# A change to a kernel

A Trainium2 kernel in raw Bass. Each change is traced through the code before it is run; then its result is given, and at the end why.

## The inputs

From the reference program:

~~~python
kernel_name = 'mk_seq_postln_d2_jaxref_r4_633cd6'
~~~

The reference program's inputs, by name, type and shape:

~~~text
L0_attn_x: float32 [4, 1024, 256]
L0_attn_A: float32 [16]
L0_attn_W_b: float32 [16, 256]
L0_attn_b_b: float32 [16]
L0_attn_W_c: float32 [256, 16]
L0_attn_b_c: float32 [256]
L0_attn_D: float32 [256]
L0_attn_W_t: float32 [1, 256]
L0_attn_b_t: float32 [1]
L0_attn_W_o: float32 [256, 256]
L0_attn_b_o: float32 [256]
L0_ffn_Wg: float32 [256, 8]
L0_ffn_W1: float32 [8, 256, 512]
L0_ffn_b1: float32 [8, 512]
L0_ffn_W2: float32 [8, 512, 256]
L0_ffn_b2: float32 [8, 256]
L1_attn_ln_w: float32 [256]
L1_attn_ln_b: float32 [256]
L1_attn_W_qkv: float32 [256, 768]
L1_attn_b_qkv: float32 [768]
L1_attn_W_proj: float32 [256, 256]
L1_attn_b_proj: float32 [256]
L1_ffn_w_gate: float32 [704, 256]
L1_ffn_w_up: float32 [704, 256]
L1_ffn_w_down: float32 [256, 704]
~~~

## The kernel

This version passes the check below. Parts that the changes do not touch are left out, as marked.

~~~python
from contextlib import ExitStack
import numpy as np
import concourse.bass as bass
from concourse import mybir
F32 = mybir.dt.float32
F32R = mybir.dt.float32r
U32 = mybir.dt.uint32
ALU = mybir.AluOpType
ACT = mybir.ActivationFunctionType
AX = mybir.AxisListType
P = 128
B, S, D = 4, 1024, 256
N = 16
TT = S // P
DC = D // P
HALF = 512
# ... lines 17 to 20 left out
HEADS, DH = 16, 16
NP = HEADS // 2
NB = 4
CH = P // DH
KT = S // P
STACK = 3 * DH
MROWS = STACK + 2
ROW = 64
# ... lines 29 to 31 left out
I = 704
IH = I // 2
BLK = 16
IC = (I + P - 1) // P
WP = 88
WT = I // WP
# ... lines 38 to 53 left out
        self.sem, self.per, self.seen = sem, per, 0
    def inc(self, ins, times=1, by=1):
        ins.then_inc(self.sem, by)
        self.seen += times * by
    def wait(self, eng, b, n, ahead=0):
        eng.wait_ge(self.sem, b * self.per + (ahead * self.per + n))
class Count:
    def __init__(self, sem):
        self.sem, self.seen = sem, 0
    def inc(self, ins, by=1):
        ins.then_inc(self.sem, by)
        self.seen += by
    def wait(self, eng, n):
        eng.wait_ge(self.sem, n)
def transformer(nc, xT, state_cols, WtT, WbT, Wc4, WoT, Dv, bo, sel, Wg, W1, b1, W2, b2, rev,
                lnw_d, lnb_d, Wqkv, bqkv_d, Wproj, bproj, w_gate, w_up, w_down, ident_d, out):
    ctx = ExitStack()
    with ctx:
        def sb(name, shape, dt=F32):
            return ctx.enter_context(nc.sbuf_tensor(name, shape, dt))
        def sem(name):
            return ctx.enter_context(nc.semaphore(name))
        ident = sb("ident", [P, P])
        Gm = sb("Gm", [P, DC, DW])
        Hz = sb("Hz", [P, B, DW])
        wg_sb = sb("wg_sb", [P, DC, E])
        b1_sb = sb("b1_sb", [P, E * HC])
        rev_sb = sb("rev_sb", [P, TT, E])
        lnw = sb("lnw", [P, DC])
        lnb = sb("lnb", [P, DC])
        wqkv = sb("wqkv", [P, DC, 3 * D])
# ... lines 85 to 92 stand in the diff
        st = sb("st", [P, TT, 6])
        mv = sb("mv", [P, TT, 2])
        stl = sb("stl", [P, TT, 6])
        mvl = sb("mvl", [P, TT, 2])
        ve = sb("ve", [P, 2, TT])
        lnv = sb("lnv", [P, 2, TT])
        y0 = sb("y0", [P, 2, TT])
        yt = sb("yt", [P, 2, TT])
        rstd = sb("rstd", [P, 2, TT])
        rt = sb("rt", [P, 6, T2, E])
        r1 = sb("r1", [P, 8, T2])
        rsA = sb("rsA", [P, T2])
        nmA = sb("nmA", [P, T2])
        wgc = sb("wgc", [P, DC, E])
        nmr = sb("nmr", [P, 2, TT])
        vl = sb("vl", [P, TT])
# ... lines 109 to 144 left out
        Qs = sb("Qs", [P, NB, S], F32R)
# ... lines 146 to 174 left out
        W1h, W1l = ([Qs[:, g + k, :].rearrange("p (c n) -> p c n", c=DC) for k in range(2)] for g in (0, 2))
# ... lines 176 to 180 left out
        lowhot = [entry(v, P) for v in (OTf[:, 0:2 * S], OTf[:, 2 * S:], Vf[:, 0:2 * S], Vf[:, 2 * S:])]
        highhot = [entry(v[:, 0:2 * TT * COLS], COLS) for v in (
            Khf, XT[:, :, :].rearrange("p c s -> p (c s)"), X[:, :, :].rearrange("p t d -> p (t d)"), Qhf)]
        GT = XT[:, 0, 0:HALF].rearrange("p (c o n) -> p c o n", c=DC, o=DC)
        HmT = XT[:, 1, 0:D].rearrange("p (o n) -> p o n", o=DC)
        Hm = XT[:, 1, D:2 * D]
        XN = Vf[:, 2 * S:4 * S].rearrange("p (t d) -> p t d", t=TT)
        Xin = XT[:, :, :].rearrange("p c s -> p (c s)").rearrange("p (t d) -> p t d", t=TT)
        Y1, Y2 = (v.rearrange("p (t d) -> p t d", t=TT) for v in (Qhf, Khf))
        R, ZN = Y1, Y2
        OP = OTf.rearrange("p (u n) -> p u n", u=NP)
        Ql = [OT[:, 3, :], Ql1[:, :]]
        Kl = [OT[:, 2, :], Kl1[:, :]]
        ON = [Pb[:, k, 0, 0:D] for k in range(2)]
        MT = XT
# ... lines 196 to 201 stand in the diff
        qmx = sb("qmx", [P, TT * D // BLK])
        qsc = sb("qsc", [P, TT * D // BLK])
        qin = sb("qin", [P, TT * D // BLK])
        PS = ctx.enter_context(nc.psum_tensor("PS", [P, 8, HALF], F32))
        def h_dram(name, shape):
            return nc.dram_tensor(name, shape, F32, kind="Internal").ap()
        x_mid = h_dram("x_mid", [B * S, D])
        y_slot = h_dram("y_slot", [TILES * ST, D])
        s_const = sem("s_const")
        s_pro = sem("s_pro")
        s_proA = sem("s_proA")
        s_scan = sem("s_scan")
        s_proT = sem("s_proT")
        s_wq = sem("s_wq")
        s_wld = [sem(f"s_wld{w}") for w in range(3)]
        s_late = sem("s_late")
# ... lines 218 to 223 stand in the diff
        SLOTS = NP * UN + NP
# ... lines 225 to 231 stand in the diff
            op=TT // 2, on=TT, mp=TT, mt=TT, pr=TT, rr=TT,
            xq=2, zq=2 + TT, am=2 + TT, xr=2, px=8, xm=2, xp=2, gup=TT, sg=TT, hh=TT, hq=TT, htp=TT, htv=TT, dp=TT, dr=TT,
            outd=16, ahead=0, chain=0,
        )
        F = {k: Flow(sem("f_" + k), v) for k, v in flows.items()}
        CHAIN, AHEAD = 92, 13
        F["ahead"].per = AHEAD
        F["chain"].per = CHAIN
        C = {k: Count(sem("c_" + k)) for k in (
            "l0", "ve", "rs", "nm", "xn", "lc", "rd", "df", "ee", "mk", "rk", "ah", "lw", "lh", "ix", "py", "mid0", "mid1",
            "tab", "b1", "w1a", "w1b", "w2a", "w2b", "xa", "xb", "xc", "b2a", "b2b", "wgs", "wgc", "gt", "gte", "gw", "hm", "ht", "hte", "hw",
            "tp", "te", "tl", "wh", "wl", "hp", "hr", "yp", "ye", "sta", "stb")}
        def unit_slot(n):
            return n + (1 + max(0, n - UN - LATER) // UN if n >= UN + SOON else 0)
        def turn_slot(p):
# ... lines 247 to 250 left out
            return (4, 5, 6, 0, 1, 2)[i % 6] if i < UN else 4 + (i - UN) % 3
        def value_bank(t):
            return (7, 3)[t % 2]
        def slot_free(i):
            before = [k for k in range(max(0, i - 8), i) if slot_bank(k) == slot_bank(i)]
            return before[-1] + 1 if before else 0
        halves = (range(0, TT // 2), range(TT // 2, TT))
        block = ctx.enter_context(nc.Block())
        wt_sb = Vf[:, 0:64].rearrange("p (c n) -> p c n", c=DC)
        wb_sb = Vf[:, 64:128].rearrange("p (c n) -> p c n", c=DC)
        wc_sb = Vf[:, 128:192].rearrange("p (c n) -> p c n", c=DC)
        wo_sb = Vf[:, 192:192 + 2 * D].rearrange("p (c n) -> p c n", c=DC)
        cols = sb("cols", [P, 7])
        bo_sb = sb("bo_sb", [1, D])
        sel_sb = sb("sel_sb", [1, 32])
        WN = [Khf[0:WP, :].rearrange("p (t k) -> p t k", t=WT),
# ... lines 267 to 278 stand in the diff
        N_CONST, N_LATE = 16 * 10, 16 * 8
        N_TURNS = (4, 8, len(turns))
        w_tile = [12 + n for n in range(4)] + [22 + n for n in range(4)] + [32 + n for n in range(6)]
        @block.sync
        def _(sp):
            def load(dst, src, done=s_const):
                sp.dma_start(dst, src).then_inc(done, 16)
            load(wt_sb, WtT.rearrange("(c p) n -> p c n", p=P))
            load(wb_sb, WbT.rearrange("(c p) n -> p c n", p=P))
            load(wc_sb, Wc4.rearrange("(c p) n -> p c n", p=P))
            load(wo_sb, WoT.rearrange("(c p) n -> p c n", p=P))
            load(cols[:, 0:4], state_cols)
            load(cols[:, 4:6], Dv)
            load(bo_sb[:, :], bo)
            load(sel_sb[:, :], sel)
            load(ident[:, :], ident_d)
# ... lines 295 to 305 left out
            def load_ffn(w, src):
                sp.dma_start(WN[w], src.rearrange("(t p) k -> p t k", p=WP if w < 2 else P)).then_inc(s_wld[w], 16)
            for b in range(B):
                sp.wait_ge(C["xn"].sem, TT * (b + 1))
                C[f"mid{b % 2}"].inc(sp.dma_start(x_mid[b * S:(b + 1) * S, :].rearrange("(t p) d -> p t d", p=P), Xa[b % 2]), by=16)
            sp.wait_ge(C["tab"].sem, 1)
            def load_w1(k):
                e = sp.value_load(tab[0:1, k:k + 1], min_val=0, max_val=E - 1)
                if k >= 2:
                    sp.wait_ge(C["wl"].sem, k - 1)
# ... lines 316 to 347 left out
            sp.wait_ge(s_wev, len(turns))
# ... lines 349 to 352 left out
            for b in range(B):
                def stack(p):
# ... lines 355 to 359 left out
                    for dst, high, parts in ((Qs, Qh, (0, 1, 0)), (Ks, Kh, (0, 0, 1))):
                        low = Ql if dst is Qs else Kl
                        if p == 0:
                            F["qkv"].wait(sp, b, 2 if dst is Qs else 4)
                        for a in range(1 if p == 0 and dst is Ks else 2):
# ... lines 365 to 367 left out
                            for row, part in enumerate(parts):
                                at = ROW * a + row * DH
                                F[f"stk{k}"].inc(sp.dma_start(dst[at:at + DH, k, :].bitcast(F32), lo if part else hi), by=16)
                def maxima_row(p):
# ... lines 372 to 374 left out
                    for a in range(2):
                        r, at = ROW * a + STACK, 2 * a * TT
                        F["mrow"].inc(sp.dma_start(
                            Qs[r:r + 2, p % NB, :].rearrange("o (t q) -> o t q", t=TT).bitcast(F32),
                            MR[at:at + 2 * TT, p % 2, :].bitcast(F32)), by=16)
# ... lines 380 to 389 left out
        def _(pool):
# ... lines 391 to 401 left out
            for k in range(TILES):
                if k >= 3:
                    pool.wait_ge(C["tp"].sem, k - 2)
                for a in range(SA):
                    C[("xa", "xb", "xc")[k % 3]].inc(pool.indirect_dma_start(
# ... lines 407 to 409 left out
            pool.wait_ge(C["py"].sem, 1)
# ... lines 411 to 415 left out
            def gathers(groups):
                for g in groups:
                    for t in (2 * g, 2 * g + 1):
                        for k, dst in enumerate((Y1, Y2)):
                            F[f"gat{g}"].inc(pool.indirect_dma_start(
                                dst[:, t, :], None, y_slot[:, :], bass.IndirectOffsetOnAxis(posb[:, k, t:t + 1], 0)), by=16)
            def residual(b, ahead):
                F["xw"].wait(pool, b, TT, ahead)
                F["xn"].inc(pool.tensor_copy(X[:, :, :], XN))
            def first_keys(b, ahead):
                F["qkv"].wait(pool, b, 4, ahead)
                for row, part in enumerate((Kh[DH:2 * DH, 0, :].bitcast(F32), Kh[DH:2 * DH, 0, :].bitcast(F32), Kl[0][DH:2 * DH, :].bitcast(F32))):
                    at = ROW + row * DH
                    F["kst"].inc(pool.dma_start(Ks[at:at + DH, 0, :].bitcast(F32), part), by=16)
            def value_ones(b, ahead):
                F["xn"].wait(pool, b, 1, ahead)
                F["vm"].inc(pool.memset(V[:, :, :, DH:32], 1.0))
            def sequence(b, more):
# ... lines 434 to 449 left out
                for k in range(2):
# ... lines 451 to 455 left out
                    F["px"].inc(pool.tensor_tensor(xq[k], xq[k], XM[k], ALU.subtract))
# ... lines 457 to 463 left out
                F["xa"].wait(pool, b, TT - 2 + TT // 2)
                F["xd"].wait(pool, b, 2 + TT // 2)
# ... lines 466 to 481 left out
        def _(act):
# ... lines 483 to 485 left out
            C["gte"].inc(act.activation(XT[:, 0, 0:HALF], PS[:, 4, :], ACT.Copy))
# ... lines 487 to 493 left out
            C["hte"].inc(act.activation(XT[:, 1, 0:D], PS[:, 6, 0:D], ACT.Copy))
# ... lines 495 to 502 left out
            def normalise(h):
                b, q = h // 2, h // 2 % 2
                act.wait_ge(C["ve"].sem, h + 1)
                C["rs"].inc(act.activation(lnv[:, 0, 0:4], ve[:, 0, 0:4], ACT.Ln))
                act.wait_ge(C["rs"].sem, 2 * h + 1)
                C["rs"].inc(act.activation(y0[:, 0, 0:4], lnv[:, 0, 0:4], ACT.Exp, scale=-0.5))
                act.wait_ge(C["nm"].sem, h + 1)
                if b >= 2 and h % 2 == 0:
                    C[f"mid{q}"].wait(act, 16 * (b // 2))
                for t in range(4):
                    C["xn"].inc(act.activation(Xa[q][:, 4 * (h % 2) + t, :], PS[:, 4 * (h % 2) + t, 0:D], ACT.Identity,
# ... lines 514 to 526 left out
            def first_high(k):
# ... lines 528 to 530 left out
                C["wh"].inc(act.activation(W1h[k % 2], W1t[k % 2], ACT.Copy))
# ... lines 532 to 535 left out
            for k in range(TILES):
# ... lines 537 to 546 left out
                if k in w_tile:
                    n = w_tile.index(k)
                    _, dst, rows, width = turns[n]
                    act.wait_ge(s_wtr, n + 1)
                    act.activation(dst, PS[0:rows, 1, 0:width], ACT.Copy).then_inc(s_wev, 1)
            def ahead_root(b, ahead):
                F["ve"].wait(act, b, 1, ahead)
                F["rs"].inc(act.activation(lnv[:, :, :], ve[:, :, :], ACT.Ln))
                F["rs"].wait(act, b, 1, ahead)
                F["rs"].inc(act.activation(y0[:, :, :], lnv[:, :, :], ACT.Exp, scale=-0.5))
            def next_rows(b, ahead, rows):
                F["nm"].wait(act, b, 1, ahead)
                for t in rows:
                    F["zn"].inc(act.activation(ZN[:, t, :], R[:, t, :], ACT.Identity, scale=rstd[:, 1, t:t + 1], bias=nmr[:, 1, t:t + 1]))
            def next_residual(rows):
                for t in rows:
                    F["xw"].inc(act.activation(XN[:, t, :], R[:, t, :], ACT.Identity, scale=rstd[:, 0, t:t + 1], bias=nmr[:, 0, t:t + 1]))
            def turned(b, ahead):
                for u in range(4):
                    c, th = u // 2, u % 2
                    F["trp"].wait(act, b, u + 1, ahead)
                    F["xt"].inc(act.activation(XT[:, c, th * HALF:(th + 1) * HALF], PS[:, u, :], ACT.Identity,
                                               scale=lnw[:, c:c + 1], bias=lnb[:, c:c + 1]))
            def qk_evac(b, ahead, units):
                for u in units:
                    F["qkp"].wait(act, b, u + 1, ahead)
                    c, w, th = u // 4, (u % 4) // 2, u % 2
                    dst = (Kh if w else Qh)[:, c, th * HALF:(th + 1) * HALF]
                    F["qka"].inc(act.activation(dst, PS[:, u % 4, :], ACT.Identity,
                                                bias=bqkv[:, w * DC + c:w * DC + c + 1]))
            def sequence(b, more):
# ... lines 578 to 580 left out
                def late_root(i):
                    F["vel"].wait(act, b, i + 1)
                    F["rsl"].inc(act.activation(ll[:, :], vl[:, :], ACT.Ln))
                    F["rsl"].wait(act, b, 2 * i + 1)
                    F["rsl"].inc(act.activation(yl[:, :], ll[:, :], ACT.Exp, scale=-0.5))
                def late_rows(i, rows):
                    F["nml"].wait(act, b, i + 1)
                    for t in rows:
                        F["xa"].inc(act.activation((OB if i else X)[:, t, :], R2[:, t, :], ACT.Identity, scale=rl[:, t:t + 1], bias=nl[:, t:t + 1]))
                qk_evac(b, 0, range(4, 8))
                for t in range(TT):
                    F["vp"].wait(act, b, t + 1)
                    if t == TT // 2:
                        F["xn"].wait(act, b, 1)
# ... lines 595 to 603 left out
                            F["ex"].inc(act.activation(Pb[:, kt % 2, 2 * qh:2 * qh + 2, :],
                                                       PS[:, 2 * qh:2 * qh + 2, :], ACT.Exp, scale=0.25))
                            if kt == 0 and p > 0 and qh == 0:
                                evac_o(p - 1)
                evac_o(NP - 1)
                if more:
                    ahead_root(b, 1)
                for n in range(TT):
                    F["mp"].wait(act, b, n + 1)
                    for c in range(DC):
                        ins = act.activation(MT[:, c, n * P:(n + 1) * P], PS[:, 4 + n % 2, c * P:(c + 1) * P],
                                             ACT.Identity, bias=bqkv[:, 2 * DC + c:2 * DC + c + 1])
                    F["mt"].inc(ins)
                late_root(0)
                late_rows(0, range(2, TT))
                def x_evac(k):
# ... lines 620 to 626 stand in the diff
                    F["zq"].wait(act, b, k + 1)
                    F["am"].inc(act.activation(m, z, ACT.Abs, scale=1.0 / FINE))
                def silu(t):
                    F["gup"].wait(act, b, t + 1)
                    if t:
                        F["hh"].wait(act, b, t)
                    F["sg"].inc(act.activation(SGb.rearrange("p (a n) -> p a n", a=2), PS[:, 0:2, 0:IH], ACT.Silu))
                def h_evac(t):
# ... lines 635 to 641 stand in the diff
                    act.activation(HT[:, 0:4, :], PS[:, 4, :].rearrange("p (c n) -> p c n", c=4), ACT.Copy)
                    act.activation(HT[:, 4, :], PS[:, 5, 0:P], ACT.Copy)
                    F["htv"].inc(act.activation(HT[0:I - 5 * P, 5, :], PS[0:I - 5 * P, 5, P:2 * P], ACT.Copy))
                w = 2 * D
                magnitude(0, XQ[:, 0:w], XW[:, 0:w])
                x_evac(0)
                act.preload_act_table_set("silu_and_others")
                magnitude(1, XQ[:, w:2 * w], XW[:, 0:w])
                silu(0)
                x_evac(1)
                for k in range(2):
                    F["px"].wait(act, b, k + 1)
                    F["xm"].inc(act.activation(XM[k], XQ[:, (2 + k) * w:(3 + k) * w], ACT.Abs))
                for t in range(TT):
                    magnitude(2 + t, qm_h, qn_h)
                    if t:
# ... lines 658 to 660 left out
                    else:
                        act.preload_act_table_set("natural_log_exp_and_others")
                        if more:
                            F["xw"].wait(act, b, TT, 1)
# ... lines 665 to 682 left out
            F["xw"].wait(act, 0, TT)
# ... lines 684 to 688 left out
        def _(pe):
# ... lines 690 to 704 left out
            for m, w in enumerate((wt_sb, wb_sb)):
# ... lines 706 to 729 left out
            def state_out(h):
# ... lines 731 to 733 left out
                for q in range(4):
                    if h >= 2:
                        pe.wait_ge(C["xn"].sem, 4 * (h - 2) + q + 1)
# ... lines 737 to 744 left out
            def ranks(g):
                h = 4 + 2 * g
                pe.wait_ge(C["mk"].sem, g + 1)
                pe.wait_ge(C["xn"].sem, 4 * h + 2)
# ... lines 749 to 767 left out
            def x_turn(k):
                pe.wait_ge(C[("xa", "xb", "xc")[k % 3]].sem, 16 * SA * (k // 3 + 1))
# ... lines 770 to 775 left out
            def first_layer(k):
                pe.wait_ge(C["tl"].sem, k + 1)
                pe.wait_ge(C["wl"].sem, k + 1)
                for hc in range(HC):
                    if k >= 2:
                        pe.wait_ge(C["hr"].sem, HC * (k - 2) + hc // 2 * 2 + 2)
                    for c in range(DC):
                        for q, (w, x) in enumerate(((W1h, XTh), (W1h, XTl), (W1l, XTh))):
# ... lines 784 to 790 left out
                if k >= 2:
                    pe.wait_ge(C["ye"].sem, k - 1)
                for a in range(SA):
                    for hc in range(HC):
                        ins = pe.matmul(PS[:, 6 + k % 2, a * D:(a + 1) * D], HTm[k % 2][:, hc, a * P:(a + 1) * P],
                                        W2t[k % 2][:, hc, :], start=(hc == 0), stop=(hc == HC - 1))
                    C["yp"].inc(ins)
            x_turn(0)
            for k in range(TILES):
                first_layer(k)
                if k + 1 < TILES:
                    x_turn(k + 1)
                if k:
                    second_layer(k - 1)
                if k in w_tile:
                    n = w_tile.index(k)
# ... lines 807 to 812 stand in the diff
            second_layer(TILES - 1)
            pe.wait_ge(s_one, 1 + 16 * 2 * NB)
            def turn(b, ahead):
                for u in range(4):
                    c, th = u // 2, u % 2
                    for q in range(4):
                        t = 4 * th + q
                        if c == 0:
                            F["zn"].wait(pe, b, t + 1, ahead)
                        ins = pe.transpose(PS[:, u, q * P:(q + 1) * P], ZN[:, t, c * P:(c + 1) * P], ident[:, :])
                    F["trp"].inc(ins)
            def qk_unit(b, ahead, u):
                c, w, th = u // 4, (u % 4) // 2, u % 2
                if u >= 4:
                    F["qkv"].wait(pe, b, u - 3, ahead)
                for kc in range(DC):
                    if w:
                        tokens = XT[:, kc, th * HALF:(th + 1) * HALF].rearrange("p (i q) -> p i q", q=P)
                    else:
                        tokens = XT[:, kc, :].rearrange("p (h i c q) -> p h c i q", h=2, i=2, c=2, q=P)[:, th, :, :, :]
# ... lines 833 to 837 left out
            def sequence(b, more):
                for u in range(4, 8):
                    qk_unit(b, 0, u)
                def values(t):
# ... lines 842 to 844 left out
                    for kc in range(DC):
                        ins = pe.matmul(PS[:, value_bank(t), 0:D], XT[:, kc, t * P:(t + 1) * P], wqkv[:, kc, 2 * D:3 * D],
                                        start=(kc == 0), stop=(kc == DC - 1))
                    F["vp"].inc(ins)
                def score_max(n):
# ... lines 850 to 858 left out
                    rows = slice(ROW * a, ROW * a + STACK)
                    F["slp"].inc(pe.matmul(PS[:, slot_bank(i), :], Qs[rows, p % NB, t * P:(t + 1) * P],
# ... lines 861 to 877 left out
                def transposed_scores(p, kt, qh):
# ... lines 879 to 881 left out
                    for a in (1, 0):
                        rows = slice(ROW * a, ROW * a + MROWS)
                        ins = pe.matmul(PS[:, 2 * qh + a, :], Ks[rows, p % NB, kt * P:(kt + 1) * P],
                                        Qs[rows, p % NB, qh * HALF:(qh + 1) * HALF], start=True, stop=True)
# ... lines 886 to 898 left out
                def keep_warm(n, a=0):
                    for k in range(n):
                        at = ROW * ((a + k) % 2)
                        pe.matmul(PS[:, 3 if at else 7, :], Qs[at:at + STACK, 0, 0:P], Ks[at:at + STACK, 0, 0:HALF], start=True, stop=True)
                def fill(n):
                    for _ in range(n):
                        pe.matmul(PS[:, 7, :], Qs[0:STACK, 0, 0:P], Ks[0:STACK, 0, 0:HALF], start=True, stop=True)
# ... lines 906 to 923 left out
                F["vm"].wait(pe, b, 1)
# ... lines 925 to 977 left out
                        ins = pe.transpose(PS[:, 4 + n % 2, c * P:(c + 1) * P], ON[n % 2][:, c * P:(c + 1) * P], ident[:, :])
                    F["mp"].inc(ins)
                    if n:
                        project(n - 1)
                project(TT - 1)
                for _ in range(36):
                    pe.matmul(PS[:, 3, 0:P], ident[:, :], ident[:, :], start=True, stop=True)
                XQv = XQ.rearrange("p (t d) -> p t d", t=TT)
                def x_tile_turn(t, bank, at):
                    if t < 4:
                        F["xq"].wait(pe, b, t // 2 + 1)
                    else:
                        F["xp"].wait(pe, b, t // 2 - 1)
                    for c in range(DC):
                        ins = pe.transpose(PS[:, bank, at + c * P:at + (c + 1) * P], XQv[:, t, c * P:(c + 1) * P], ident[:, :])
                    return ins
# ... lines 994 to 1008 stand in the diff
                    if t >= 2:
                        F["dr"].wait(pe, b, t - 1)
                    for c in range(IC):
                        k = min(P, I - c * P)
                        ins = pe.matmul(PS[:, 6 + t % 2, 0:D], HT[0:k, c, :], wdT[0:k, c, :],
                                        start=(c == 0), stop=(c == IC - 1))
                    F["dp"].inc(ins)
                x_tile_turn(0, 4, 0)
                F["trp"].inc(x_tile_turn(1, 4, D))
                gate_up(0)
                F["trp"].inc(x_tile_turn(2, 5, 0))
                for t in range(TT):
                    if t + 1 < TT:
                        gate_up(t + 1)
                    elif more:
                        F["hh"].wait(pe, b, TT)
                        turn(b, 1)
                    if t:
                        down(t - 1)
                    if more and t == TT - 1:
# ... lines 1029 to 1038 stand in the diff
                    if t + 3 < TT:
                        ins = x_tile_turn(t + 3, 5, D)
                    F["htp"].inc(ins)
                if more:
                    qk_unit(b, 1, 1)
                down(TT - 1)
                if more:
                    for u in (2, 3):
                        qk_unit(b, 1, u)
            turn(0, 0)
            F["xt"].wait(pe, 0, 4)
            for u in range(4):
                qk_unit(0, 0, u)
            for b in range(B - 1):
                sequence(b, True)
            sequence(B - 1, False)
        @block.vector
        def _(dve):
# ... lines 1057 to 1082 left out
            pro(dve.tensor_tensor(below[:, :], below[:, :], ident[:, :], ALU.subtract))
# ... lines 1084 to 1095 left out
            def norm(h):
# ... lines 1097 to 1103 left out
                C["ve"].inc(dve.tensor_scalar(ve[:, 0, 0:4], mv[:, 0:4, 1], LN_EPS, None, ALU.add))
                C["lc"].inc(dve.tensor_copy(rt[:, 0, 4 * (h % 4):4 * (h % 4) + 4, :], PS[:, 4 * (h % 2):4 * (h % 2) + 4, D:DW]))
                dve.wait_ge(C["rs"].sem, 2 * h + 2)
                r = rsA[:, 4 * (h % 4):4 * (h % 4) + 4]
                pro(dve.tensor_tensor(yt[:, 0, 0:4], y0[:, 0, 0:4], y0[:, 0, 0:4], ALU.mult))
                pro(dve.tensor_tensor(yt[:, 0, 0:4], yt[:, 0, 0:4], ve[:, 0, 0:4], ALU.mult))
                pro(dve.tensor_scalar(yt[:, 0, 0:4], yt[:, 0, 0:4], -0.5, 1.5, ALU.mult, ALU.add))
                pro(dve.tensor_tensor(r, yt[:, 0, 0:4], y0[:, 0, 0:4], ALU.mult))
                C["nm"].inc(dve.scalar_tensor_tensor(nmA[:, 4 * (h % 4):4 * (h % 4) + 4], mv[:, 0:4, 0], -1.0, r, ALU.mult, ALU.mult))
# ... lines 1113 to 1117 left out
            def choose(g):
# ... lines 1119 to 1130 left out
                pro(dve.tensor_tensor(one(4), one(1), one(0), ALU.subtract))
                C["df"].inc(dve.tensor_tensor(one(4), one(4), rsA[:, :], ALU.mult))
            def place(g):
# ... lines 1134 to 1141 left out
                bb = slice(2 * g, 2 * g + 2)
# ... lines 1143 to 1151 left out
            def weights(g):
                dve.wait_ge(C["ee"].sem, g + 1)
                bb = slice(2 * g, 2 * g + 2)
# ... lines 1155 to 1191 left out
            pro(dve.tensor_tensor(shift[:, :], upto[:, :], tiles_of[:, :], ALU.subtract))
# ... lines 1193 to 1203 left out
            dve.sem_inc(C["py"].sem, 1)
# ... lines 1205 to 1216 left out
            pro(dve.tensor_tensor(hot[:, :, 1:E - 1], past[:, :, 0:E - 2], past[:, :, 1:E - 1], ALU.subtract))
# ... lines 1218 to 1221 left out
            for e in range(E):
                dst = tmp1 if e else b1t
                pro(dve.tensor_tensor(dst[:, :, :], hot[:, :, e].unsqueeze(2).to_broadcast([P, TILES, HC]),
# ... lines 1225 to 1228 left out
            def quant(src, parts, n, dst, xn, m):
                nb = n // BLK
                v3 = lambda t: t.rearrange("p (k w) -> p k w", w=BLK)
                bc = lambda t: t[0:parts, 0:nb].unsqueeze(2).to_broadcast([parts, nb, BLK])
                yield dve.tensor_reduce(qmx[0:parts, 0:nb], v3(src), AX.X, ALU.max, apply_absolute_value=True)
                yield dve.tensor_scalar(qsc[0:parts, 0:nb], qmx[0:parts, 0:nb], 1.0 / 6.0, 1e-12, ALU.mult, ALU.max)
                yield dve.tensor_scalar(qmx[0:parts, 0:nb], qsc[0:parts, 0:nb], 1.0 + 2.0 ** -22, None, ALU.mult)
                yield dve.reciprocal(qin[0:parts, 0:nb], qmx[0:parts, 0:nb])
                yield dve.tensor_tensor(v3(xn), v3(src), bc(qin), ALU.mult)
                yield dve.tensor_scalar(m.bitcast(U32), xn.bitcast(U32), 0x7FFFFFFF, None, ALU.bitwise_and)
                yield dve.tensor_scalar(m, m, 1.0, STEP, ALU.max, ALU.mult)
                yield dve.tensor_tensor(xn, xn, m, ALU.add)
                yield dve.tensor_tensor(xn, xn, m, ALU.subtract)
                yield dve.tensor_tensor(v3(dst), v3(xn), bc(qsc), ALU.mult)
            def block_scales(src, parts, n, sl, link):
                link(dve.tensor_reduce(qmx[0:parts, sl], src.rearrange("p (k w) -> p k w", w=BLK), AX.X, ALU.max, apply_absolute_value=True))
                link(dve.tensor_scalar(qsc[0:parts, sl], qmx[0:parts, sl], 1.0 / 6.0, 1e-12, ALU.mult, ALU.max))
                link(dve.reciprocal(qin[0:parts, sl], qsc[0:parts, sl]))
            def round_blocks(b, k, src, n, sl, dst, z, m, link, meanwhile, between=lambda: None, room=lambda: None):
                v3 = lambda t: t.rearrange("p (k w) -> p k w", w=BLK)
                bc = lambda t: t[:, sl].unsqueeze(2).to_broadcast([P, n // BLK, BLK])
                F["zq"].inc(dve.scalar_tensor_tensor(v3(z), v3(src), UNDER, bc(qin), ALU.mult, ALU.mult))
                meanwhile()
                F["am"].wait(dve, b, k + 1)
                link(dve.scalar_tensor_tensor(z, m, FLOOR, z, ALU.max, ALU.add))
                between()
                link(dve.scalar_tensor_tensor(z, m, FLOOR, z, ALU.max, ALU.subtract))
                room()
                return dve.scalar_tensor_tensor(v3(dst), v3(z), -1.0 / FINE, bc(qsc), ALU.mult, ALU.mult)
            def weight_quant():
                for w in range(3):
                    dve.wait_ge(s_wld[w], 16)
                    parts, n = (WP, WT * D) if w < 2 else (P, DC * I)
                    flat = WN[w].rearrange("p t k -> p (t k)")
                    for h in range(2):
                        sl = flat[:, h * n // 2:(h + 1) * n // 2]
                        for ins in quant(sl, parts, n // 2, sl, WQ1[0:parts, 0:n // 2], WQ2[0:parts, 0:n // 2]):
                            pro(ins)
                            yield
                    dve.sem_inc(s_wqn, 1)
            def first_low(k):
                dve.wait_ge(C["wh"].sem, k + 1)
                C["wl"].inc(dve.tensor_tensor(W1l[k % 2], W1t[k % 2], W1h[k % 2].bitcast(F32), ALU.subtract))
            def x_low(k):
                dve.wait_ge(C["te"].sem, k + 1)
                C["tl"].inc(dve.tensor_tensor(XTl[k % 2], PS[:, 0, :].rearrange("p (c n) -> p c n", c=DC),
                                              XTh[k % 2].bitcast(F32), ALU.subtract))
            first_low(0)
            x_low(0)
            first_low(1)
            x_low(1)
            later = weight_quant()
# ... lines 1281 to 1286 stand in the diff
                next(later, None)
                dve.wait_ge(C["yp"].sem, SA * (k + 1))
                dve.wait_ge(C["b2a" if k % 2 == 0 else "b2b"].sem, 16 * (k // 2 + 1))
                if k >= 2:
                    dve.wait_ge(C["sta" if k % 2 == 0 else "stb"].sem, 16 * (k // 2))
                C["ye"].inc(dve.tensor_tensor(Ym[k % 2], PS[:, 6 + k % 2, :].rearrange("p (a d) -> p a d", a=SA),
                                              b2t[k % 2].unsqueeze(1).to_broadcast([P, SA, D]), ALU.add))
            dve.wait_ge(s_wev, len(turns))
            dve.sem_inc(s_room, 1)
            def row_statistics(src, rows, link):
                for t in rows:
                    ins = dve.bn_stats(st[:, t, :], src[:, t, :])
                link(ins)
                for t in rows:
                    ins = dve.bn_aggr(mv[:, t, :], st[:, t, :])
                link(ins)
            def combine(b, ahead, link, rows):
# ... lines 1304 to 1312 left out
                row_statistics(R, rows, link)
            def linked(b, flow, count, ahead=0):
                def link(ins):
# ... lines 1316 to 1318 left out
                return link
            def ahead_variance(link):
                link(dve.tensor_scalar(ve[:, 1, :], mv[:, :, 1], 1.0 + LN_EPS, LN_EPS * LN_EPS, ALU.mult, ALU.add))
                F["ve"].inc(dve.tensor_scalar(ve[:, 0, :], mv[:, :, 1], LN_EPS, None, ALU.add))
            def ahead_norm(b, ahead, link):
                F["rs"].wait(dve, b, 2, ahead)
                link(dve.tensor_tensor(yt[:, :, :], y0[:, :, :], y0[:, :, :], ALU.mult))
                link(dve.tensor_tensor(yt[:, :, :], yt[:, :, :], ve[:, :, :], ALU.mult))
                link(dve.tensor_scalar(yt[:, :, :], yt[:, :, :], -0.5, 1.5, ALU.mult, ALU.add))
                link(dve.tensor_tensor(rstd[:, :, :], yt[:, :, :], y0[:, :, :], ALU.mult))
                F["nm"].inc(dve.scalar_tensor_tensor(nmr[:, :, :], mv[:, :, 0].unsqueeze(1).to_broadcast([P, 2, TT]), -1.0,
                                                     rstd[:, :, :], ALU.mult, ALU.mult))
            def qk_low(b, ahead, units):
                for u in units:
# ... lines 1333 to 1335 left out
                    sl = slice(th * HALF, (th + 1) * HALF)
                    F["qkv"].inc(dve.scalar_tensor_tensor(lo[c][:, sl], PS[:, u % 4, :], bqkv[:, w * DC + c:w * DC + c + 1],
                                                          hi[:, c, sl].bitcast(F32), ALU.add, ALU.subtract))
                    F["qkv"].wait(dve, b, u + 1, ahead)
            def sequence(b, more):
                links = [0]
                link = linked(b, "chain", links)
# ... lines 1343 to 1347 left out
                def late_norm(i, last, own, ahead_units=((), ())):
                    link(last)
                    for t in range(TT):
                        ins = dve.bn_aggr(mvl[:, t, :], stl[:, t, :])
                    link(ins)
                    F["vel"].inc(dve.tensor_scalar(vl[:, :], mvl[:, :, 1], LN_EPS, None, ALU.add))
                    qk_low(b, 1, ahead_units[0])
                    F["rsl"].wait(dve, b, 2 * i + 2)
                    if i:
                        F["xa"].wait(dve, b, TT - 2)
                    link(dve.tensor_tensor(tl[:, :], yl[:, :], yl[:, :], ALU.mult))
                    link(dve.tensor_tensor(tl[:, :], tl[:, :], vl[:, :], ALU.mult))
                    link(dve.tensor_scalar(tl[:, :], tl[:, :], -0.5, 1.5, ALU.mult, ALU.add))
                    link(dve.tensor_tensor(rl[:, :], tl[:, :], yl[:, :], ALU.mult))
                    F["nml"].inc(dve.scalar_tensor_tensor(nl[:, :], mvl[:, :, 0], -1.0, rl[:, :], ALU.mult, ALU.mult))
                    qk_low(b, 1, ahead_units[1])
                    for t in range(own):
                        F["xd"].inc(dve.tensor_scalar((OB if i else X)[:, t, :], R2[:, t, :], mvl[:, t, 0:1], rl[:, t:t + 1],
                                                      ALU.subtract, ALU.mult))
# ... lines 1367 to 1374 left out
                def negated_maxima(p):
                    F["sld"].wait(dve, b, unit_slot(UN * (p + 1) - 1) + 1)
                    link(dve.tensor_reduce(NM[:, :, :], MX[:, p % 2, :, :, :], AX.X, ALU.max, negate=True))
                    link(dve.tensor_copy(NMs[:, :, 0, :], NM[:, :, :]))
                    F["nms"].inc(dve.tensor_tensor(NMs[:, :, 1, :], NM[:, :, :], NMs[:, :, 0, :].bitcast(F32), ALU.subtract))
# ... lines 1380 to 1394 left out
                F["xn"].wait(dve, b, 1)
                for t in range(TT):
                    ins = dve.scalar_tensor_tensor(X[:, t, :], X[:, t, :], 2.0, bproj_sb[:, :], ALU.mult, ALU.add)
                F["x2"].inc(ins)
# ... lines 1399 to 1402 left out
                def proj_add(n):
                    F["pr"].wait(dve, b, n + 1)
                    if n == 0:
                        F["x2"].wait(dve, b, 1)
# ... lines 1407 to 1410 left out
                for n in range(TT):
# ... lines 1412 to 1416 left out
                    link(dve.reciprocal(rc[:, qh, :], heads[:, :, qh, DH]))
# ... lines 1418 to 1434 left out
                b_of = lambda g: slice(g * nb, (g + 1) * nb)
                def quant_x(g, meanwhile):
                    if g:
                        F["xa"].wait(dve, b, 2 * g)
                        F["xq"].wait(dve, b, g)
                    else:
                        F["xd"].wait(dve, b, 2)
                    block_scales(x_of(g), P, w, b_of(g), link)
                    F["xq"].inc(round_blocks(b, g, x_of(g), w, b_of(g), XQ[:, g * w:(g + 1) * w], XW[:, 0:w], XQ[:, g * w:(g + 1) * w],
                                             link, meanwhile))
                def maxima_x(g):
                    F["xa"].wait(dve, b, 2 * g)
                    link(dve.tensor_reduce(qmx[:, b_of(g)], x_of(g).rearrange("p (k w) -> p k w", w=BLK), AX.X, ALU.max,
                                           apply_absolute_value=True))
                def scales_x(g):
# ... lines 1450 to 1458 stand in the diff
                    F["hh"].inc(dve.tensor_tensor(Hb.rearrange("p (a n) -> p a n", a=2), PS[:, 2:4, 0:IH],
                                                  SGb.rearrange("p (a n) -> p a n", a=2), ALU.mult))
                    F["hh"].wait(dve, b, t + 1)
                    h_b = slice(0, I // BLK)
                    block_scales(Hb, P, I, h_b, link)
                    def meanwhile():
                        if t >= 2:
# ... lines 1466 to 1475 stand in the diff
                late_statistics("dr", TT - 3)
                late_statistics("dr", TT - 2)
                if more:
                    F["htp"].wait(dve, b, TT)
                    qk_low(b, 1, (0, 1))
                ffn_add(TT - 1)
                late_norm(1, late_statistics("dr", TT - 1), TT // 2, ((2,), (3,)) if more else ((), ()))
                assert links[0] == CHAIN, links
                assert not more or steps[0] == AHEAD, steps
            first = [0]
            step = linked(0, "ahead", first)
            for g in range(TT // 2):
                combine(0, 0, step, (2 * g, 2 * g + 1))
            ahead_variance(step)
            ahead_norm(0, 0, step)
            F["nm"].wait(dve, 0, 1)
            for t in range(TT):
                F["xw"].inc(dve.tensor_scalar(XN[:, t, :], R[:, t, :], rstd[:, 0, t:t + 1], nmr[:, 0, t:t + 1], ALU.mult, ALU.add))
# ... lines 1494 to 1543 left out
~~~

## The check

Each version is built for the chip and then run in the instruction-level simulator with its race detector on. The run must end, and the outputs must be finite and agree with the reference within bounds. A version can fail by a data race, a semaphore race, a deadlock, NaN or inf, wrong values, a read of memory that it has not written, or a refusal by the build. The simulator fills memory that was never written with NaN and refuses most reads of bytes that still belong to an earlier tile.

## Change 1, to the kernel above

~~~diff
--- before.py
+++ after.py
@@ -85,8 +85,10 @@
         bqkv = sb("bqkv", [P, 3 * DC])
         wproj = sb("wproj", [P, DC, D])
         bproj_sb = sb("bproj_sb", [P, D])
-        wgT = sb("wgT", [P, DC, I])
-        wuT = sb("wuT", [P, DC, I])
+        wgT = sb("wgT", [P, DC, I], F32R)
+        wuT = sb("wuT", [P, DC, I], F32R)
+        wgL = sb("wgL", [P, DC, I], F32R)
+        wuL = sb("wuL", [P, DC, I], F32R)
         wdT = sb("wdT", [P, IC, D])
         X = sb("X", [P, TT, D])
         XT = sb("XT", [P, DC, S])
@@ -196,6 +198,7 @@
         XQ = Pf[0]
         OB = XQ.rearrange("p (t d) -> p t d", t=TT)
         XW = Pf[1][:, TT * D // 2:]
+        XFh, XFl = Qs[:, 0:2, :], Qs[:, 2:4, :]
         SGb, Hb, qn_h, qm_h, HQ = (OTf[:, k * I:(k + 1) * I] for k in range(5))
         HT = Pf[1][:, 0:IC * P].rearrange("p (c n) -> p c n", c=IC)
         XM = [XW[:, 2 * D:4 * D], OTf[:, 5 * I:5 * I + 2 * D]]
@@ -218,6 +221,7 @@
         s_wqn = sem("s_wqn")
         s_wtr = sem("s_wtr")
         s_wev = sem("s_wev")
+        s_wlo = sem("s_wlo")
         s_one = sem("s_one")
         s_room = sem("s_room")
         UN = 2 * TT * 2
@@ -225,7 +229,7 @@
         STK, KST = 16 * 12, 16 * 3
         flows = dict(
             **{f"gat{g}": 16 * 4 for g in range(4)}, xin=16, cp=1, svc=1, y1=TT, y2=TT,
-            ve=1, rs=2, nm=1, vel=2, rsl=4, nml=2, zn=TT, xn=1, xw=TT, xa=TT - 2 + TT // 2, xd=2 + TT // 2, x2=1, vm=1, trp=4 + 2, xt=4 + 2, xl=TT - 3,
+            ve=1, rs=2, nm=1, vel=2, rsl=4, nml=2, zn=TT, xn=1, xw=TT, xa=TT - 2 + TT // 2, xd=2 + TT // 2, x2=1, vm=1, trp=4 + 2, xt=4 + 2, xl=TT - 3, xlo=TT - 1,
             qkp=8, qka=8, qkv=8, vp=TT, vv=TT, **{f"stk{k}": NP // NB * STK - (0 if k else KST) for k in range(NB)}, kst=KST, mrow=16 * 2 * NP,
             slp=SLOTS, sld=SLOTS, nms=NP,
             bp=2 * KT * NP, ex=2 * KT * NP, pv=2 * KT * NP, ov=NP,
@@ -267,12 +271,13 @@
               XT[:, :, :].rearrange("p c s -> p (c s)")[0:WP, :].rearrange("p (t k) -> p t k", t=WT),
               X[:, :, :].rearrange("p t d -> p (t d)")[:, 0:DC * I].rearrange("p (t k) -> p t k", t=DC)]
         WQ1, WQ2 = Ql1[:, :].bitcast(F32), Kl1[:, :].bitcast(F32)
-        turns = []
-        for w, wT in enumerate((wgT, wuT)):
+        turns, low_turns = [], []
+        for w, (wT, wL) in enumerate(((wgT, wgL), (wuT, wuL))):
             for c in range(DC):
                 for a in range(2):
                     turns.append(([(0, P, q * WP, WN[w][:, 4 * a + q, c * P:(c + 1) * P], WP) for q in range(4)],
                                   wT[:, c, a * IH:(a + 1) * IH], P, IH))
+                    low_turns.append(wL[:, c, a * IH:(a + 1) * IH])
         for c in range(IC):
             k = min(P, I - c * P)
             turns.append(([(0, k, q * P, WN[2][:, q, c * P:c * P + k], P) for q in range(DC)], wdT[0:k, c, :], k, D))
@@ -620,7 +625,7 @@
                     F["trp"].wait(act, b, 4 + k + 1)
                     w = 2 - k
                     for t in range(2 * k, 2 * k + w):
-                        ins = act.activation(XT[:, :, t * P:(t + 1) * P],
+                        ins = act.activation(XFh[:, :, t * P:(t + 1) * P],
                                              PS[:, 4 + k, t % 2 * D:(t % 2 + 1) * D].rearrange("p (c n) -> p c n", c=DC), ACT.Copy)
                     F["xt"].inc(ins)
                 def magnitude(k, m, z):
@@ -635,7 +640,7 @@
                     F["htp"].wait(act, b, t + 1)
                     if t + 3 < TT:
                         n = t + 3
-                        F["xl"].inc(act.activation(XT[:, :, n * P:(n + 1) * P],
+                        F["xl"].inc(act.activation(XFh[:, :, n * P:(n + 1) * P],
                                                    PS[:, 5, D:2 * D].rearrange("p (c n) -> p c n", c=DC), ACT.Copy))
                     if t:
                         F["dp"].wait(act, b, t)
@@ -807,6 +812,7 @@
                     pe.wait_ge(s_wqn, 1 + sum(n >= m for m in N_TURNS))
                     if n:
                         pe.wait_ge(s_wev, n)
+                        pe.wait_ge(s_wlo, min(n, len(low_turns)))
                     for p0, p1, at, src, w in turns[n][0]:
                         ins = pe.transpose(PS[p0:p1, 1, at:at + w], src, ident[0:w, 0:w])
                     ins.then_inc(s_wtr, 1)
@@ -994,15 +1000,13 @@
                 def gate_up(t):
                     if t:
                         F["hh"].wait(pe, b, t)
-                    if t >= 3:
-                        F["xl"].wait(pe, b, t - 2)
-                    else:
-                        F["xt"].wait(pe, b, 4 + t // 2 + 1)
-                    for w, wT in enumerate((wgT, wuT)):
+                    F["xlo"].wait(pe, b, max(1, t))
+                    for w, (wh, wl) in enumerate(((wgT, wgL), (wuT, wuL))):
                         for a in range(2):
                             for c in range(DC):
-                                ins = pe.matmul(PS[:, 2 * w + a, 0:IH], XT[:, c, t * P:(t + 1) * P],
-                                                wT[:, c, a * IH:(a + 1) * IH], start=(c == 0), stop=(c == DC - 1))
+                                for q, (x, m) in enumerate(((XFh, wh), (XFh, wl), (XFl, wh))):
+                                    ins = pe.matmul(PS[:, 2 * w + a, 0:IH], x[:, c, t * P:(t + 1) * P], m[:, c, a * IH:(a + 1) * IH],
+                                                    start=(c == 0 and q == 0), stop=(c == DC - 1 and q == 2))
                     F["gup"].inc(ins)
                 def down(t):
                     F["htv"].wait(pe, b, t + 1)
@@ -1029,10 +1033,8 @@
                         F["xt"].wait(pe, b, 4, 1)
                         qk_unit(b, 1, 0)
                     F["hq"].wait(pe, b, t + 1)
-                    if t == 0:
-                        F["xt"].wait(pe, b, 4 + 2)
-                    elif t + 2 < TT:
-                        F["xl"].wait(pe, b, t)
+                    if t + 2 < TT:
+                        F["xlo"].wait(pe, b, t + 2)
                     for c in range(IC):
                         k = min(P, I - c * P)
                         ins = pe.transpose(PS[0:k, 4 + c // 4, (c % 4) * P:(c % 4 + 1) * P], HQ[:, c * P:c * P + k], ident[:, :])
@@ -1281,6 +1283,10 @@
             for k in range(TILES):
                 if k + 2 < TILES:
                     first_low(k + 2)
+                if k - 1 in w_tile and w_tile.index(k - 1) < len(low_turns):
+                    n = w_tile.index(k - 1)
+                    dve.wait_ge(s_wev, n + 1)
+                    dve.tensor_tensor(low_turns[n], PS[:, 1, 0:IH], turns[n][1].bitcast(F32), ALU.subtract).then_inc(s_wlo, 1)
                 next(later, None)
                 if k + 2 < TILES:
                     x_low(k + 2)
@@ -1450,9 +1456,25 @@
                     link(dve.tensor_scalar(qsc[:, b_of(g)], qmx[:, b_of(g)], 1.0 / 6.0, 1e-12, ALU.mult, ALU.max))
                     link(dve.tensor_scalar(qmx[:, b_of(g)], qsc[:, b_of(g)], 1.0 + 2.0 ** -22, None, ALU.mult))
                     F["xr"].inc(dve.reciprocal(qin[:, b_of(g)], qmx[:, b_of(g)]))
+                def x_low(t):
+                    if t < 2:
+                        F["xt"].wait(dve, b, 4 + 1)
+                        at = slice(0, 2 * P)
+                        src = PS[:, 4, :].rearrange("p (t c n) -> p c t n", t=2, c=DC)
+                        split = lambda v: v[:, :, at].rearrange("p c (t n) -> p c t n", t=2)
+                    else:
+                        if t == 2:
+                            F["xt"].wait(dve, b, 4 + 2)
+                        else:
+                            F["xl"].wait(dve, b, t - 2)
+                        at = slice(t * P, (t + 1) * P)
+                        src = PS[:, 5, (t > 2) * D:(t > 2) * D + D].rearrange("p (c n) -> p c n", c=DC)
+                        split = lambda v: v[:, :, at]
+                    F["xlo"].inc(dve.tensor_tensor(split(XFl), src, split(XFh).bitcast(F32), ALU.subtract))
                 quant_x(0, lambda: maxima_x(2))
                 scales_x(2)
                 maxima_x(3)
+                x_low(0)
                 quant_x(1, lambda: scales_x(3))
                 for t in range(TT):
                     F["sg"].wait(dve, b, t + 1)
@@ -1466,10 +1488,13 @@
                             ffn_add(t - 2)
                         if t >= 3:
                             late_statistics("dr", t - 3)
+                    def between():
+                        if t + 2 < TT:
+                            x_low(t + 2)
                     def room():
                         if t:
                             F["htp"].wait(dve, b, t)
-                    F["hq"].inc(round_blocks(b, 2 + t, Hb, I, h_b, HQ, qn_h, qm_h, link, meanwhile, room=room))
+                    F["hq"].inc(round_blocks(b, 2 + t, Hb, I, h_b, HQ, qn_h, qm_h, link, meanwhile, between, room))
                     if more and t == 2:
                         ahead_norm(b, 1, step)
                 ffn_add(TT - 2)
~~~

### Trace

**Step 1. The hunks.**
1. `wgT`, `wuT` become F32R; new `wgL`, `wuL` of `[P, 2, 704]` F32R.
2. `XFh = Qs[:, 0:2, :]`, `XFl = Qs[:, 2:4, :]`.
3. New semaphore `s_wlo`.
4. New flow `xlo`, per = 7.
5. `low_turns`: 8 slices of `wgL`/`wuL`, matching `turns[0..7]`.
6. `x_evac` writes `XFh` in place of `XT`.
7. `h_evac` writes `XFh` in place of `XT`.
8. The PE weight turn into bank 1 also waits `s_wlo >= min(n, 8)`.
9. `gate_up` waits on `xlo` in place of `xt`/`xl` and issues three F32R matmuls per chunk into banks 0-3.
10. The hidden transposes into banks 4 and 5 wait `xlo >= t+2` in place of `xt`/`xl`.
11. DVE writes `low_turns[n]` from `PS[:, 1, 0:IH]` and increments `s_wlo`.
12. DVE `x_low(t)` reads banks 4 and 5, writes `XFl`, increments `xlo`; `x_low(0)` is called.
13. `between()` calls `x_low(t+2)`.

**Step 2. Space.** Growth is 2 × 2 × 704 × 4 = 11,264 bytes per partition. Many allocations sit in lines left out, so the total cannot be formed. The base aliases buffers heavily, so a refusal for space remains possible.

**Step 3. Operand legality.** `wgT`, `wuT` and `XFh` are written as F32R by ACT Copy, as `W1h` is. `low_turns` and `XFl` are written as F32R by DVE `tensor_tensor` with one PSUM input and one SBUF input bitcast to F32, the form of the top-level `x_low`. The Trainium skill, PSUM page, allows one PSUM tensor input per VectorE instruction; each has one. The inner `x_low(0)` has free dims `c t n` = 2×2×128 on all three operands. Each matmul has both operands F32R, with 352 output columns in one bank. `start` is set only at c=0, q=0 of each bank.

**Step 4. `s_wlo`.** `w_tile` = 12-15, 22-25, 32-37. At DVE trip k=13, n=0: wait `s_wev >= 1` (ACT copy done), read bank 1, `s_wlo` = 1. At PE trip k=13, n=1: wait `s_wev >= 1` and `s_wlo >= 1`, then overwrite bank 1. Could this cycle? Before the low at trip 13, DVE needs `yp >= 13·SA` (trip 12), which PE gives in `second_layer(12)` at trip 13, issued ahead of the weight turn. `first_low(15)` needs `wh >= 16` from ACT, in lines left out. The lows run at trips 13-16 and 23-26, 8 increments in all. Turns 8-13 wait for 8, reached at trip 26. Bank 1 is read by ACT, then DVE, then rewritten by PE, each behind a wait.

**Step 5. `xlo` count.** `x_low(0)` (tiles 0 and 1) gives 1. `between()` at t=0..5 runs `x_low(2..7)`, giving 2..7. The total of 7 equals `TT - 1`. `gate_up(0)` and `gate_up(1)` wait for 1, `gate_up(2)` for 2, `gate_up(7)` for 7, so each tile's low part is written before use. Each `x_low` first waits on `xt` or `xl`, so the removed waits for the high part are covered through it.

**Step 6. Cycles in the FFN.** `x_low(0)` needs `xt >= 5` from `x_evac(0)`, which needs `trp >= 5`, which needs `xq >= 1` from `quant_x(0)`, earlier on DVE. ACT's `magnitude(1)` follows `x_evac(0)`. `quant_x(1)` then gives `xq = 2` for `x_tile_turn(2)`. At t=0, `x_low(2)` needs `xt >= 6` from `x_evac(1)`, after `silu(0)`, with `trp >= 6`. At t=1, `x_low(3)` needs `xl >= 1` from `h_evac(0)`, which needs `htp >= 1`, which needs `hq >= 1` and `xlo >= 2`, both from DVE trip 0. The chain closes if `h_evac(t-1)` is issued without waiting on DVE trip t's later work; its call is in lines left out.

**Step 7. Writes to `Qs`.** The FFN writes to `Qs` follow `trp >= 5`, incremented by PE transposes issued after the attention matmuls that read `Qs`. The Trainium skill, PSUM page, states that matmuls complete in program order. The next sequence's `stack(0)` DMA into `Qs` waits `qkv >= 2` of that sequence, produced by `qk_low(b, 1, (0, 1))` after `htp >= TT`, which follows `gate_up(7)` on PE. `x_low(7)` precedes `gate_up(7)` through `xlo >= 7`. Slot 0 is ordered. The later stacks' waits are left out.

**Step 8. Bank 4.** PE writes (`trp` 5), ACT reads (`xt` 5), DVE reads (`xlo` 1). PE rewrites at t=0 after `xlo >= 2`. DVE does not read bank 4 again in the loop, so this bank is ordered.

**Step 9. Bank 5, PE against readers.** At trip t ≤ 5, PE waits `xlo >= t+2`, so `x_low(t+2)` has finished reading bank 5. At t=6 there is no such wait, but `hq >= 7` follows `x_low(7)`, and `gate_up(7)` has already waited for 7.

**Step 10. Bank 5, ACT against DVE.** `h_evac(0)` issues, in order:
- `F["xl"].inc(act.activation(XFh[..tile 3..], PS[:, 5, D:2*D]))`
- `act.activation(HT[:, 0:4, :], PS[:, 4, :])`
- `act.activation(HT[:, 4, :], PS[:, 5, 0:P])`
- `F["htv"].inc(act.activation(HT[0:64, 5, :], PS[0:64, 5, P:2*P]))`

`xl` rises after the first read; two more ACT reads of bank 5 follow it. DVE `x_low(3)` waits only `F["xl"].wait(dve, b, 1)` and then reads `PS[:, 5, D:2*D]` on all 128 partitions.

Does anything order it after `htv >= 1`? The DVE waits before it in trip 1 are `sg >= 2`, `hh >= 2`, `am >= 4` and its own links. `meanwhile` does nothing for t < 2. `am >= 4` comes from `magnitude(3)`, which opens ACT's trip t=1. The block `if t:` after it skips t=0, and `h_evac` carries its own `if t:` for `dp`, so it is meant to start at index 0. This points to `h_evac(t-1)` inside that block (body left out), issued after `magnitude(2+t)`. Then `am >= 4` precedes `h_evac(0)` and orders nothing after it. No printed DVE line waits on `htv` before `x_low`.

DVE reaches `between()` one instruction after `am >= 4` and blocks on `xl`. It starts its bank 5 read as ACT goes on to the bank 4 copy and then the two bank 5 copies. The Trainium skill, PSUM page, states that a ScalarE read with a VectorE read on one bank × quadrant collides even at disjoint columns. The base had no DVE reader of bank 5 in this loop. The same pair recurs for `x_low(3..7)` against `h_evac(0..4)` in every sequence. `x_low(2)` is clear: `h_evac(0)` sits behind `htp >= 1`, which needs `xlo >= 2`.

**Step 11. Values.** hi·hi + hi·lo + lo·hi omits only lo·lo. Every slice of `wgL`, `wuL` and `XFl` has a writer, so no wrong value or unwritten read follows.

**Step 12. Forecast.** The counts match and no cycle shows in the printed lines. The unordered ACT and DVE reads of bank 5 exist on every schedule, first at t=1 of sequence 0, given the placement of `h_evac` inferred in step 10. A refusal for SBUF space would come earlier but is only possible. The forecast is a PSUM bank conflict on bank 5, reported as a data race.

Verdict before the run: it fails with a data race (chance of passing: 27 in 100).

### Result

The version failed with a data race.

~~~text
PsumBankConflict: PSUM bank conflict (core 0): DVE READ(PS) and the earlier Activation READ(PS) both use PSUM bank 5, partitions 0-31, and nothing orders them: the earlier instruction is Activation instruction #516 and engine DVE is only synchronized with Activation instructions through #513.
Prior Instruction I-3485 : ACT Activation out=[dt.float32@Pb_set+2688:[[4096, 64], [1, 128]]] in=[dt.float32@PS_set+2688:[[4096, 64], [1, 128]], 0, 1, 0] func=ActivationFunctionType.Copy  update:S[f_htv]++1
Current Instruction I-18321 : DVE TensorTensor wait:S[f_xl]>=1 out=[dt.float32r@Qs_set+2432:[[4096, 128], [1024, 2], [1, 128]]] in=[dt.float32@PS_set+2816:[[4096, 128], [1, 256]], dt.float32@Qs_set+384:[[4096, 128], [1024, 2], [1, 128]]] op=AluOpType.subtract  update:S[f_xlo]++1
~~~

## Trying a fix

Step 10 found this fault: I-18321 is `x_low(3)`, waiting only for `f_xl` >= 1, and the earlier Activation instruction #516, I-3485, is the `htv` copy of `h_evac(0)`. DVE's knowledge stops at #513, so its wait must reach that last bank 5 read.

~~~diff
--- before.py
+++ after.py
@@ -1467,5 +1467,5 @@
                             F["xt"].wait(dve, b, 4 + 2)
                         else:
-                            F["xl"].wait(dve, b, t - 2)
+                            F["htv"].wait(dve, b, t - 2)
                         at = slice(t * P, (t + 1) * P)
                         src = PS[:, 5, (t > 2) * D:(t > 2) * D + D].rearrange("p (c n) -> p c n", c=DC)
~~~

`htv` >= t - 2 follows the `xl` copy and every bank 5 read of `h_evac(t - 3)`; the next such reads sit behind `htp`, which needs this `xlo`. The count reaches 5 of 8. The added dependency is `dp`, raised on PE before the `htp` already needed, so no cycle shows. `xl` keeps its increments without a waiter, which is harmless. The main risk is a later fault in left-out lines, such as stack writes to `Qs`. Chance of passing: 85 in 100.

The patched version passed the check.

The run confirms that one changed wait suffices in the simulator; it was not run on a chip. The patch cures the fault and keeps every other line of the change. It gives up the overlap of the DVE subtraction with the later ACT copies of the same `h_evac`, bank 4's included, and with the `dp` wait ahead of them. That the calls of `h_evac` after `h_evac(0)` run where the trace placed them still rests on left-out lines.

## Why change 1 failed

The rule cited in step 10 decides it: ScalarE and VectorE collide on one bank × quadrant, read against read included, even at disjoint columns. Before the change the printed `xl` waits were PE's, and no printed DVE line read bank 5 in this loop. A chip would be harmed whenever the reads overlap: the PSUM page reports `PSUM_COLLISION` and wrong read data.

The trace in hindsight. Step 10 decided it. It rested on a guess that the left-out `if t:` body calls `h_evac(t-1)` after `magnitude(2+t)`. The message settles this for `h_evac(0)`: had it come before `magnitude(3)`, the DVE wait `am >= 4` would already have covered the reported copy. Steps 4, 6 and 7 also rested on left-out lines. The space doubt of step 2 (11,264 bytes) is settled: the kernel built and ran. The patched version keeps the same buffers, `s_wlo` waits and `xlo` count of 7, so its pass settles the cycle and later-stack doubts for that version in the simulator. The recurrence for `x_low(4..7)` follows if the left-out body places the later `h_evac` calls in the same way; the message reports only `x_low(3)`.

To carry over. When a change adds another engine's read or write of a PSUM bank, check that every access of the other engines to that bank × quadrant is ordered before or after it, directly or through other waits. A wait for the copy of the same columns may leave later accesses unordered. List the instructions that follow the incrementing one on that engine.
